# A change to a kernel

A Trainium2 kernel in raw Bass. Each change is traced through the code before it is run; then its result is given, and at the end why.

## The inputs

From the reference program:

~~~python
kernel_name = 'mk_hybrid_d1_jaxref_r8_d1f7bb'
~~~

The reference program's inputs, by name, type and shape:

~~~text
L0_attn_a_x: float32 [32, 256, 128]
L0_attn_a_Wq: float32 [128, 128]
L0_attn_a_bq: float32 [128]
L0_attn_a_Wk: float32 [128, 128]
L0_attn_a_bk: float32 [128]
L0_attn_a_Wv: float32 [64, 128]
L0_attn_a_bv: float32 [64]
L0_attn_a_Wqv: float32 [512, 128]
L0_attn_a_bqv: float32 [512]
L0_attn_a_Ws: float32 [1, 40]
L0_attn_a_bs: float32 [1]
L0_attn_a_Wf: float32 [128, 128]
L0_attn_a_bf: float32 [128]
L0_attn_a_Wr1: float32 [256, 128]
L0_attn_a_br1: float32 [256]
L0_attn_a_Wr2: float32 [128, 256]
L0_attn_a_br2: float32 [128]
L0_attn_a_g1: float32 [128]
L0_attn_a_b1: float32 [128]
L0_attn_a_g2: float32 [128]
L0_attn_a_b2: float32 [128]
L0_attn_b_W_q: float32 [128, 128]
L0_attn_b_W_k: float32 [128, 128]
L0_attn_b_W_v: float32 [128, 128]
L0_attn_b_W_o: float32 [128, 128]
L0_attn_b_beta_param: float32 [16]
L0_ffn_W1: float32 [8, 512, 128]
L0_ffn_b1: float32 [8, 512]
L0_ffn_W2: float32 [8, 128, 512]
L0_ffn_b2: float32 [8, 128]
~~~

## The kernel

This version passes the check below. Parts that the changes do not touch are left out, as marked.

~~~python
import concourse.bass as bass
import concourse.mybir as mybir
from contextlib import ExitStack
F32 = mybir.dt.float32
BF16 = mybir.dt.bfloat16
ALU = mybir.AluOpType
ACT = mybir.ActivationFunctionType
AX = mybir.AxisListType
P = 128
NB, T = 32, 256
NT = T // P
H, HD, R, QK = 16, 8, 8, 32
RD = R * HD
NPART = 3
SROWS = NPART * NPART * HD
MROW = 96
KROWS = MROW + NPART
# ... lines 18 to 23 left out
def active(j, u, lag, total=NB):
    return not isinstance(j, int) or 0 <= 2 * j + u - lag < total
def pair(j, u, lag):
    return j + (u - lag) // 2, (u - lag) % 2
# ... lines 28 to 36 left out
def apart(eng, spare):
    eng.sem_inc(spare, 1)
# ... lines 39 to 41 left out
    def sem(name):
        return ctx.enter_context(nc.semaphore(f"{prefix}_{name}"))
    return sb, sem
def attention_a(nc, d):
    ctx = ExitStack()
    with ctx:
        def sb(name, shape, dt=F32):
            return ctx.enter_context(nc.sbuf_tensor(name, shape, dt))
        def sem(name):
            return ctx.enter_context(nc.semaphore(name))
# ... lines 52 to 83 left out
        parts = [sb(f"a_parts{i}", [P, 2, NPART, T], BF16) for i in range(2)]
        q_st = [sb(f"a_q_st{i}", [P, H, T], BF16) for i in range(2)]
# ... lines 86 to 89 left out
        mpart = sb("a_mpart", [P, NT, 2, NPART, H // 2], BF16)
        mt = [sb(f"a_mt{i}", [NPART * H // 2, T], BF16) for i in range(2)]
# ... lines 92 to 107 left out
        mt_ps = qk_ps[0:NPART * H // 2, 0:T // 2].bitcast(BF16)
        spare = sem("a_spare")
# ... lines 110 to 114 left out
        ffn_b_in = sem("a_ffn_b_in")
        ffn_in = [sem(f"a_ffn_in{i}") for i in range(2)]
        ffn_p = sem("a_ffn_p")
        ffn_d = sem("a_ffn_d")
        ffn_out = sem("a_ffn_out")
        blank = sem("a_blank")
        fold_p = sem("a_fold_p")
        folded = sem("a_folded")
        x_in = sem("a_x_in")
        stats_d = sem("a_stats_d")
        mv_d = sem("a_mv_d")
        norm_d = sem("a_norm_d")
        y_d = sem("a_y_d")
        z_d = sem("a_z_d")
        z_t = sem("a_z_t")
        xn_d = sem("a_xn_d")
        qk_p = sem("a_qk_p")
        qk_d = sem("a_qk_d")
        split_d = sem("a_split_d")
        parts_out = sem("a_parts_out")
        stack_in = [sem(f"a_stack_in{i}") for i in range(2)]
        v_p = sem("a_v_p")
        v_d = sem("a_v_d")
        score = sem("a_score")
        maxed = sem("a_maxed")
# ... lines 140 to 146 stand in the diff
        pv = sem("a_pv")
        ov_d = sem("a_ov_d")
        post = sem("a_post")
        cexp_d = sem("a_cexp_d")
        prod_d = sem("a_prod_d")
        ao_d = sem("a_ao_d")
# ... lines 153 to 162 stand in the diff
        N_LOAD, N_LOAD_V = 4, 8
        FOLD_AT = range(1, 1 + NG // 2)
        block = ctx.enter_context(nc.Block())
        @block.sync
        def _(sp):
            def load_weights():
                for dst, src in ((ident[:, :], d["ident"]), (cols[:, :], d["a_cols"]),
                                 (w_q[:, :], d["a_Wq"]), (w_k[:, :], d["a_Wk"])):
                    sp.dma_start(dst, src).then_inc(loaded, 16)
                for dst, src in ((w_v[:, 0:RD], d["a_Wv_t"]), (b_v[:, 0:RD], d["a_bv_b"]),
                                 (w_qv[:, :, :], d["a_Wqv"].rearrange("(c p) f -> p c f", p=P)),
                                 (w_vn[:, :], d["a_Wv"]),
                                 (s_qv[:, :, :], d["a_sel_qv"].rearrange("(c p) f -> p c f", p=P)),
                                 (s_v[:, :], d["a_sel_v"]),
                                 (b_qv[:, :, :], d["a_bqv_b"].rearrange("(c p) f -> p c f", p=P)),
                                 (b_vr[:, :], d["a_bv_r"])):
                    sp.dma_start(dst, src).then_inc(loaded_v, 16)
# ... lines 180 to 189 left out
                sp.wait_ge(ffn_d, q + 1)
                if q:
                    sp.wait_ge(ffn_out, q * 32)
                for c in range(2):
                    sp.dma_start(d["folded"].rearrange("(q g c) p f -> q c p g f", g=2, c=2)[q, c],
                                 ffn[q % 2][:, :, :]).then_inc(ffn_out, 16)
            def body(j, u):
                n = 2 * j + u
                i = u
                if active(j, u, -1):
                    if not isinstance(j, int) or n >= 1:
                        sp.wait_ge(z_d, n * NT)
                        apart(sp, spare)
                    if not isinstance(j, int) or n >= 0:
                        sp.wait_ge(x_in, (n + 1) * 16)
                        apart(sp, spare)
                    at = pair(j, u, -1)
# ... lines 207 to 222 stand in the diff
                    sp.wait_ge(y_out, n * 16)
                    apart(sp, spare)
                    at = pair(j, u, 0)
# ... lines 226 to 233 stand in the diff
                    sp.dma_start(parts_dram[i].rearrange("c p t -> p c t"),
                                 parts[i][:, :, :, :].rearrange("p q c t -> p (q c) t")).then_inc(parts_out, 16)
                if active(j, u, 0):
                    sp.wait_ge(parts_out, (n + 1) * 16)
                    apart(sp, spare)
                    if isinstance(j, int) and n < 2:
                        sp.wait_ge(zeros_d, 2 * (n + 1))
                    for half_ in range(2):
                        hs = slice(half_ * H // 2, (half_ + 1) * H // 2)
                        if not isinstance(j, int) or n >= 2:
                            sp.wait_ge(shifted, (n - 2) * H + (half_ + 1) * H // 2)
                            apart(sp, spare)
                        for a in range(NPART):
                            sp.dma_start(q_st[i][a * NPART * HD:(a + 1) * NPART * HD, hs, :],
                                         parts_dram[i, a].rearrange("(d h) t -> d h t", d=HD)[:, hs].unsqueeze(0)
                                         .broadcast_to([NPART, HD, H // 2, T])).then_inc(stack_in[half_], 16)
                        sp.dma_start(k_st[i][0:SROWS, hs, :],
# ... lines 251 to 258 stand in the diff
                    apart(sp, spare)
                    sp.wait_ge(ao_out, (n - 3) * 16)
                    apart(sp, spare)
                    sp.dma_start(ao_dram[at[0], at[1]], ao[1 - i][:, :, :]).then_inc(ao_out, 16)
                if isinstance(j, int) and n in FOLD_AT:
                    store_ffn(n - 1)
            pipeline(sp, body, ahead=1)
            sp.wait_ge(y_out, NB * 16)
            sp.wait_ge(ao_out, NB * 16)
            sp.wait_ge(ffn_out, NG * 16)
        @block.gpsimd
        def _(pool):
            pool.memset(half[:, :], -0.5).then_inc(half_d, 1)
            pool.wait_ge(half_d, 1)
            def body(j, u):
                n = 2 * j + u
                i = u
                if active(j, u, 3):
# ... lines 277 to 280 left out
                    pool.tensor_tensor(
                        prod[:, :, :].rearrange("p g (r e) -> p g r e", r=R),
                        ov[o][:, :, 0:RD].rearrange("p g (r e) -> p g r e", r=R),
                        wgt[:, :, :].unsqueeze(3).broadcast_to([P, H * NT, R, HD]), ALU.mult).then_inc(prod_d, 1)
# ... lines 285 to 314 left out
                if isinstance(j, int) and 0 <= n < 2:
                    pool.memset(k_st[i][MROW:P, :, :], 1.0).then_inc(ones_d, 1)
# ... lines 317 to 319 left out
        def _(act):
            act.wait_ge(loaded, N_LOAD * 16)
            act.mul(b_qs[:, :], cols[:, 0:1], HD ** -0.5).then_inc(folded, 1)
# ... lines 323 to 331 left out
            def body(j, u):
                n = 2 * j + u
                i = u
                for s in range(H):
# ... lines 336 to 339 left out
                    if s == 4 and active(j, u, 0):
                        act.wait_ge(qk_p, n + 1)
                        act.activation(qk[i][:, 0, :], qk_ps[:, 0:T], ACT.Identity, scale=HD ** -0.5,
                                       bias=b_qs[:, 0:1]).then_inc(qk_d, 1)
                        act.activation(qk[i][:, 1, :], qk_ps[:, T:2 * T], ACT.Identity,
                                       bias=cols[:, 1:2]).then_inc(qk_d, 1)
                    if s == 0 and isinstance(j, int) and n in FOLD_AT:
                        act.wait_ge(ffn_p, n)
                        if n > 2:
                            act.wait_ge(ffn_out, (n - 2) * 32)
                        act.copy(ffn[(n - 1) % 2][:, :, :].rearrange("p g f -> p (g f)"), zv_ps[:, :]
                                 ).then_inc(ffn_d, 1)
                    if s == 9 and isinstance(j, int) and n == 0:
                        values_weights()
                    for half_ in range(2):
                        if s == MT_AT[half_] and active(j, u, 1):
# ... lines 356 to 363 stand in the diff
                        act.wait_ge(shifted, b * H + h + 1)
                        if h >= 4 or not isinstance(j, int) or b >= 1:
                            act.wait_ge(pv, b * H + h - 3)
                        act.activation(prob[h % 4][:, :, :].rearrange("p a b -> p (a b)"), t_ps[h % 2][:, :],
                                       ACT.Exp).then_inc(exped, 1)
                    lag, g = (lag, h // 2 - 1) if h >= 2 else (lag + 1, H // 2 - 1)
                    b = n - lag
                    if h % 2 == 0 and active(j, u, lag):
                        act.wait_ge(pv, b * H + 2 * g + 2)
                        if g == 0 and (not isinstance(j, int) or b >= 2):
                            act.wait_ge(prod_d, b - 1)
                        act.copy(ov[(i + lag) % 2][:, 4 * g:4 * g + 4, :],
                                 o_ps[g % 2][:, 0:4 * VC].rearrange("p (g c) -> p g c", g=4)[:, :, 0:CQ]
                                 ).then_inc(ov_d, 1)
                    if s == 15 and active(j, u, 2):
                        act.wait_ge(post, (n - 2) * POST + 5)
# ... lines 380 to 384 left out
        def _(pe):
# ... lines 386 to 398 left out
            def fold(q):
# ... lines 400 to 402 left out
                pe.wait_ge(ffn_in[q % 2], (q // 2 + 1) * 32)
                for g in range(2):
                    at = 2 * g * P
                    for c in range(NI):
                        pe.matmul(zv_ps[:, at:at + P], w1[q % 2][:, g, c, :], w2[q % 2][:, g, c, :],
                                  start=c == 0, stop=c == NI - 1)
                    at += P
                    for c in range(NI):
                        pe.matmul(zv_ps[:, at:at + P], b1[:, 2 * q + g, c:c + 1].broadcast_to([P, P]),
                                  w2[q % 2][:, g, c, :], start=c == 0, stop=False)
                    mm = pe.matmul(zv_ps[:, at:at + P], one_row[:, :], b2[:, 2 * q + g, :], start=False, stop=True)
                mm.then_inc(ffn_p, 1)
            def body(j, u):
                n = 2 * j + u
                i = u
                def score_unit(s, t):
                    if s in S_AT and active(j, u, 1):
                        b, o, g = n - 1, 1 - i, S_AT.index(s)
                        if g % (H // 4) == 0 and t == 0:
                            pe.wait_ge(stack_in[g // (H // 4)], (b + 1) * 4 * 16)
                        w = 2 * g + t
                        if w >= 2 or not isinstance(j, int) or b >= 1:
                            pe.wait_ge(maxed, b * H + w - 1)
                        for hh in range(2):
                            mm = pe.matmul(s_ps[t][:, hh * T:(hh + 1) * T],
                                           q_st[o][0:MROW, 2 * g + hh, t * P:(t + 1) * P],
                                           k_st[o][0:MROW, 2 * g + hh, :], start=True, stop=True)
                        mm.then_inc(score, 1)
                for s in range(H):
                    if s == 0 and isinstance(j, int) and n in FOLD_AT:
                        pe.wait_ge(v_d, n)
                        fold(n - 1)
                    if s == 9 and isinstance(j, int) and n == 0:
                        values_weights()
                    if s == 1 and active(j, u, 0):
                        if isinstance(j, int) and n in FOLD_AT:
                            pe.wait_ge(ffn_d, n)
                        pe.wait_ge(z_d, (n + 1) * NT)
                        if not isinstance(j, int) or n >= 1:
# ... lines 442 to 445 left out
                    if s == 3 and active(j, u, 0):
                        pe.wait_ge(xn_d, n + 1)
                        if not isinstance(j, int) or n >= 2:
                            pe.wait_ge(mt_d, 2 * (n - 1))
# ... lines 450 to 456 left out
                    score_unit(s, 0)
                    for half_ in range(2):
                        if s == MT_AT[half_] and active(j, u, 1):
                            b = n - 1
                            pe.wait_ge(mp_d, b * MP + 4 * (half_ + 1))
                            pe.wait_ge(qk_d, min(n + 1, NB) * 2 if isinstance(j, int) else (n + 1) * 2)
                            if half_ or not isinstance(j, int) or b >= 1:
                                pe.wait_ge(mt_d, 2 * b + half_)
                            for t in range(NT):
                                mm = pe.transpose(mt_ps[:, t * P:(t + 1) * P],
                                                  mpart[:, t, half_, :, :].rearrange("p a h -> p (a h)"),
                                                  ident16[:, :])
                            mm.then_inc(mt_p, 1)
                    lag, h = (1, s - OFF) if s >= OFF else (2, s + H - OFF)
                    if active(j, u, lag):
                        b, o = n - lag, (i + lag) % 2
# ... lines 473 to 479 stand in the diff
                            mm = pe.matmul(t_ps[h % 2][:, c * T:(c + 1) * T],
                                           k_st[o][0:KROWS, h, c * P:(c + 1) * P], q_st[o][0:KROWS, h, :],
                                           start=True, stop=True)
                        mm.then_inc(shifted, 1)
                    score_unit(s, 1)
                    lag, h = (lag, h - 1) if h else (lag + 1, H - 1)
                    if active(j, u, lag):
                        b, o = n - lag, (i + lag) % 2
                        g = h // 2
                        pe.wait_ge(exped, b * H + h + 1)
                        if h == 0:
                            pe.wait_ge(v_d, b + 1)
                        if h % 2 == 0 and (g >= 2 or not isinstance(j, int) or b >= 1):
                            pe.wait_ge(ov_d, b * (H // 2) + g - 1)
                        for t in range(NT):
                            for c in range(NT):
# ... lines 496 to 501 left out
        def _(dve):
            def stack_zeros(i):
                dve.memset(k_st[i][64:MROW, :, :], 0.0).then_inc(zeros_d, 1)
                dve.memset(q_st[i][64:MROW, :, :], 0.0).then_inc(zeros_d, 1)
# ... lines 506 to 511 left out
            def body(j, u):
# ... lines 513 to 524 left out
                def split_max(half_, k):
                    b = n - 1
                    hs = slice(half_ * H // 2, (half_ + 1) * H // 2)
                    high, mid, low = (mpart[:, :, half_, c, :] for c in range(NPART))
                    if k:
                        dve.wait_ge(mp_d, b * MP + 4 * half_ + k)
                    else:
                        dve.wait_ge(maxed, b * H + 8 * (half_ + 1))
                        if later(2):
                            dve.wait_ge(mt_p, 2 * (b - 1) + half_ + 1)
                    step = (lambda: dve.tensor_copy(high, nmax[:, :, hs]),
                            lambda: dve.tensor_tensor(nrest[:, :, hs], nmax[:, :, hs], high, ALU.subtract),
                            lambda: dve.tensor_copy(mid, nrest[:, :, hs]),
                            lambda: dve.tensor_tensor(low, nrest[:, :, hs], mid, ALU.subtract))[k]
# ... lines 539 to 562 left out
                def weigh(k, b, o):
                    def wide(a):
                        return a[:, :].unsqueeze(2).broadcast_to([P, H * NT, R])
# ... lines 566 to 574 left out
                    step = (
                        lambda: dve.reciprocal(inv[:, :], ov[o][:, :, CS]),
                        lambda: dve.tensor_tensor(comp[:, :, :], ov[o][:, :, CC:CS], wide(inv), ALU.mult),
                        lambda: dve.tensor_tensor(
                            by_head(comp2), by_head(comp), vp[o][:, :, CQ:CQ + H].rearrange("p i h -> p h i")
                            .unsqueeze(3).broadcast_to([P, H, NT, R]), ALU.add),
# ... lines 581 to 620 left out
                if active(j, u, 0):
# ... lines 622 to 627 left out
                    dve.tensor_tensor(vp[i][:, :, :], zv_ps[:, 0:NT * VC].rearrange("p (i c) -> p i c", i=NT),
                                      b_v[:, :].unsqueeze(1).broadcast_to([P, NT, VC]), ALU.add).then_inc(v_d, 1)
# ... lines 630 to 632 left out
def dense(nc, d):
    ctx = ExitStack()
    with ctx:
        sb, sem = memory(nc, ctx, "b")
# ... lines 637 to 649 left out
        yb, z, on = two("yb", [P, C, P]), two("z", [P, C, P]), two("on", [P, C * P])
# ... lines 651 to 656 left out
        spare = sem("spare")
# ... lines 658 to 680 left out
        has = lambda j, u, lag: active(j, u, lag, NU)
        later = lambda j, n, k: not isinstance(j, int) or n >= k
# ... lines 683 to 685 left out
        def _(sp):
# ... lines 687 to 694 left out
            def body(j, u):
                n, i = 2 * j + u, u
                if has(j, u, -1):
                    at = pair(j, u, -1)
# ... lines 699 to 715 left out
                if has(j, u, 1):
                    at = pair(j, u, 1)
# ... lines 718 to 726 left out
                if has(j, u, 3):
                    sp.wait_ge(x2_d, n - 2)
                    apart(sp, spare)
                    at = pair(j, u, 3)
# ... lines 731 to 736 left out
        def _(pool):
# ... lines 738 to 746 left out
            rows = lambda a: a[:, :].unsqueeze(1).broadcast_to([P, C, P])
            def body(j, u):
# ... lines 749 to 754 left out
                if has(j, u, 2):
# ... lines 756 to 762 left out
                    pool.tensor_tensor(xb[i][:, :, :], x1[i][:, :, :],
                                       wc[i][:, 1, :].unsqueeze(1).broadcast_to([P, C, P]), ALU.add
# ... lines 765 to 919 left out
def attention_b(nc, d):
    ctx = ExitStack()
    with ctx:
        sb, sem = memory(nc, ctx, "c")
        SEG = 64
        NS = T // SEG
        HV = H * HD
        MW = HV + H
        VP = 2 * 2 * (HD + 1)
        WIN = 96
        VW = VP * (H // 2 - 1) + WIN
        ST = 8
# ... lines 932 to 951 left out
        parts = two("parts", [P, 2, NPART, T], BF16)
        q_st, k_st = two("q_st", [P, H, T], BF16), two("k_st", [P, H, T], BF16)
# ... lines 954 to 963 left out
        mpart = sb("mpart", [P, NT, 2, NPART, H // 2], BF16)
        mt = [sb(f"mt{i}", [NPART * H // 2, T], BF16) for i in range(2)]
        prob = [sb(f"prob{i}", [P, T]) for i in range(4)]
        dinv, ad = sb("dinv", [P, NT, H]), sb("ad", [P, NT, P])
        at_b = sb("at", [P, T])
        xt, x3, xb, x4 = (two(a, [P, NT, P]) for a in ("xt", "x3_", "xb", "x4_"))
        z4, z4t = sb("z4", [P, NT, P]), sb("z4t", [P, T])
        bank = [ctx.enter_context(nc.psum_tensor(f"c_bank{i}", [P, 512], F32)) for i in range(6)]
        ps_a, ps_b, ps_c, s_ps = *bank[0:3], bank[3:5]
        t_ps = bank[5][:, 0:T]
        o_ps = ctx.enter_context(nc.psum_tensor("c_o_bank", [P, NT, 512], F32))
        mt_ps = ps_a[0:NPART * H // 2, 0:T // 2].bitcast(BF16)
        spare, loaded, loaded_late = sem("spare"), sem("loaded"), sem("loaded_late")
        const_d, beta_d = sem("const_d"), sem("beta_d")
        mask_d = sem("mask_d")
        zeros_d, ones_d = sem("zeros_d"), sem("ones_d")
        x_in, xt_in, wc_in = sem("x_in"), sem("xt_in"), sem("wc_in")
        stat_d = [sem(f"stat_d{i}") for i in range(2)]
        mv_d = [sem(f"mv_d{i}") for i in range(2)]
        norm_d = [sem(f"norm_d{i}") for i in range(2)]
        z_d, zt_p, zt_d = sem("z_d"), sem("zt_p"), sem("zt_d")
        kq_p, kq_d = sem("kq_p"), sem("kq_d")
        pn_d, nexp_d, sg_d = sem("pn_d"), sem("nexp_d"), sem("sg_d")
        split_d, parts_out = sem("split_d"), sem("parts_out")
        stack_in = [sem(f"stack_in{i}") for i in range(2)]
        vs_p = sem("vs_p")
        vs_d = sem("vs_d")
        v_d = sem("v_d")
        sk_p, sk_d = sem("sk_p"), sem("sk_d")
        mem_p = sem("mem_p")
        mz_d = sem("mz_d")
        read_p = sem("read_p")
        read_d = sem("read_d")
# ... lines 997 to 1003 stand in the diff
        at_p, at_d = sem("at_p"), sem("at_d")
        wo_p, x3_d, xb_d = sem("wo_p"), sem("x3_d"), sem("xb_d")
        z4_d, z4_p, z4t_d, g_p, x4_d, x4_out = (sem(a) for a in ("z4_d", "z4_p", "z4t_d", "g_p", "x4_d", "x4_out"))
        USES_A = [(at_d, 2, 3), (kq_d, 2, 0), (mt_d, 2, 1)]
        USES_B = [(zt_d, 1, 0), (x3_d, 1, 3), (vs_d, 2, 0), (z4t_d, 1, 3), (x4_d, 1, 3)]
        def free(eng, uses, k, j, u):
            n = 2 * j + u
            if not isinstance(j, int):
                s, per, lag = uses[k - 1]
                eng.wait_ge(s, (n - lag - (k == 0) + 1) * per)
                return
            for m, (s, per, lag) in enumerate(uses):
                done = min(n - lag - (m >= k) + 1, NB)
                if done > 0:
                    eng.wait_ge(s, done * per)
# ... lines 1019 to 1027 stand in the diff
                                                                        e=HD + 1)[:, :, :, p]
        def turn(s):
            return (1, s - OFF) if s >= OFF else (2, s + ST - OFF)
        def before(lag, g):
            return (lag, g - 1) if g else (lag + 1, ST - 1)
        block = ctx.enter_context(nc.Block())
        @block.sync
        def _(sp):
            def load_weights():
                for dst, src in ((ident[:, :], d["ident"]),
                                 (w_kq[:, :, :].rearrange("p a f -> p (a f)"), d["b_Wkq_t"]),
                                 (w_v[:, :], d["b_Wv_t"])):
                    sp.dma_start(dst, src).then_inc(loaded, 16)
                for dst, src in ((causal32[:, :], d["causal"]), (diag[:, :], d["diag"]), (w_o[:, :], d["b_Wo_t"]),
                                 (beta[:, 0:1], d["b_beta"])):
# ... lines 1043 to 1054 stand in the diff
                        sp.wait_ge(x_in, (n + 2) * 16)
                        apart(sp, spare)
                    if later(j, n, 0):
                        sp.wait_ge(z_d, (n + 1) * NT)
                        apart(sp, spare)
                    sp.dma_start(x[i][:, :, :], x_dram[at[0], at[1]]).then_inc(x_in, 16)
                if isinstance(j, int) and n == -2:
                    load_weights()
                if active(j, u, 2):
                    at = pair(j, u, 2)
                    sp.wait_ge(xt_in, (n - 2) * 16)
                    apart(sp, spare)
                    sp.wait_ge(wc_in, (n - 2) * 16)
                    apart(sp, spare)
                    if later(j, n, 4):
                        sp.wait_ge(x3_d, n - 3)
                        apart(sp, spare)
                        sp.wait_ge(g_p, n - 3)
                        apart(sp, spare)
                        sp.wait_ge(xb_d, n - 3)
                        apart(sp, spare)
                    sp.dma_start(xt[i][:, :, :], x_dram[at[0], at[1]]).then_inc(xt_in, 16)
                    sp.dma_start(wc[i][:, :, :].rearrange("p a f -> p (a f)"), wc_dram[at[0]]).then_inc(wc_in, 16)
                def stack(h2):
                    hs = slice(h2 * H // 2, (h2 + 1) * H // 2)
                    if later(j, n, 2):
                        sp.wait_ge(shifted, (n - 2) * ST + (h2 + 1) * ST // 2)
                        apart(sp, spare)
                    for a in range(NPART):
                        sp.dma_start(q_st[i][a * NPART * HD:(a + 1) * NPART * HD, hs, :],
                                     parts_dram[i, NPART + a].rearrange("(d h) t -> d h t", d=HD)[:, hs]
                                     .unsqueeze(0).broadcast_to([NPART, HD, H // 2, T])
                                     ).then_inc(stack_in[h2], 16)
                    sp.dma_start(k_st[i][0:SROWS, hs, :],
                                 parts_dram[i, 0:NPART].rearrange("c (d h) t -> (c d) h t", d=HD)[:, hs]
                                 .unsqueeze(0).broadcast_to([NPART, NPART * HD, H // 2, T])
                                 ).then_inc(stack_in[h2], 16)
                if active(j, u, 0):
                    sp.wait_ge(split_d, (n + 1) * SPLIT)
                    apart(sp, spare)
                    sp.dma_start(parts_dram[i].rearrange("c p t -> p c t"),
                                 parts[i][:, :, :, :].rearrange("p q c t -> p (q c) t")).then_inc(parts_out, 16)
                    sp.wait_ge(parts_out, (n + 1) * 16)
                    apart(sp, spare)
# ... lines 1099 to 1108 stand in the diff
                    sp.wait_ge(x4_d, n - 2)
                    apart(sp, spare)
                    sp.wait_ge(x4_out, (n - 3) * 16)
                    apart(sp, spare)
                    sp.dma_start(out_dram[at[0], at[1]], x4[1 - i][:, :, :]).then_inc(x4_out, 16)
            pipeline(sp, body, ahead=2)
            sp.wait_ge(x4_out, NB * 16)
        @block.gpsimd
        def _(pool):
            def const(k, ins):
                ins.then_inc(const_d, 1)
                pool.wait_ge(const_d, k)
            def value_consts(i):
                const(3 + 7 * i, pool.memset(uv[i][:, :, :], 0.0))
                const(4 + 7 * i, pool.memset(uv[i][0:SEG, :, HV:MW], 1.0))
                const(5 + 7 * i, pool.memset(vb[i][:, :, :], 0.0))
                for t in range(NT):
                    for h2 in range(2):
                        const(6 + 7 * i + 2 * t + h2, pool.memset(value_part(vb[i], t, h2)[:, :, :, HD:], 1.0))
            const(1, pool.memset(half[:, :], -0.5))
            const(2, pool.memset(skn[:, :, :], 0.0))
            def stack_ones(i):
                pool.memset(k_st[i][MROW:P, :, :], 1.0).then_inc(ones_d, 1)
# ... lines 1132 to 1138 left out
            def body(j, u):
                n, i = 2 * j + u, u
                if active(j, u, 1):
                    b, o = n - 1, 1 - i
                    pool.wait_ge(vs_d, 2 * (b + 1))
                    if later(j, b, 2):
                        pool.wait_ge(pv, (b - 1) * ST)
                    apart(pool, spare)
                    for k in range(VD):
                        t, h2 = k // 2, k % 2
                        pool.tensor_scalar(value_part(vb[o], t, h2)[:, :, :, 0:HD],
                                           vs[h2 * SEG:(h2 + 1) * SEG, 2 * t:2 * t + 2, :].rearrange(
                                               "k s (g a e) -> k s g a e", a=2, e=HD)[:, :, :, h2],
# ... lines 1152 to 1181 left out
                if active(j, u, 3):
# ... lines 1183 to 1186 left out
                    pool.tensor_tensor(xb[1 - i][:, :, :], x3[1 - i][:, :, :],
                                       wc[1 - i][:, 1, :].unsqueeze(1).broadcast_to([P, NT, P]), ALU.add
# ... lines 1189 to 1201 left out
        def _(act):
            act.wait_ge(loaded, N_LOAD * 16)
            act.copy(ident16[:, :], ident[:, :]).then_inc(mask_d, 1)
            def masks():
                act.wait_ge(loaded_late, N_LATE * 16)
                act.copy(causal[:, :].rearrange("p (c f) -> p c f", c=4),
                         causal32[:, 0:P].unsqueeze(1).broadcast_to([P, 4, P])).then_inc(mask_d, 1)
                act.copy(causal_t[:, :].rearrange("p (c f) -> p c f", c=NS),
                         causal32[:, P:].unsqueeze(1).broadcast_to([P, NS, SEG])).then_inc(mask_d, 1)
                act.activation(bexp[:, :], beta[:, 0:1], ACT.Exp, scale=-1.0).then_inc(beta_d, 1)
            def body(j, u):
                n, i = 2 * j + u, u
                for s in range(ST):
                    lag, g = turn(s)
                    if active(j, u, lag):
                        b = n - lag
                        act.wait_ge(shifted, b * ST + g + 1)
                        if g >= 4 or later(j, b, 1):
                            act.wait_ge(pv, b * ST + g - 3)
# ... lines 1221 to 1236 left out
                    if s == 0 and active(j, u, 0):
                        act.wait_ge(zt_p, n + 1)
                        act.copy(zt[i][:, :, :, :], ps_b[:, 0:T].rearrange("p (s t) -> p s t", s=NS).unsqueeze(2)
                                 .broadcast_to([P, NS, 2, SEG])).then_inc(zt_d, 1)
                    if s == 1 and active(j, u, 0):
                        act.wait_ge(kq_p, n + 1)
                        act.copy(kq[i][:, 0, :], ps_a[:, 0:T]).then_inc(kq_d, 1)
                        act.mul(kq[i][:, 1, :], ps_a[:, T:2 * T], HD ** -0.5).then_inc(kq_d, 1)
                    if s == 3 and active(j, u, 0):
                        act.wait_ge(vs_p, n + 1)
                        if later(j, n, 2):
                            act.wait_ge(mem_p, (n - 1) * 3)
                        else:
                            act.wait_ge(const_d, 9 + 7 * n)
                        act.copy(uv[i][0:SEG, :, 0:HV], ps_b[0:SEG, 0:(NS - 1) * P].rearrange("p (s f) -> p s f", f=P)
                                 ).then_inc(vs_d, 1)
                        if later(j, n, 1):
                            act.wait_ge(v_d, n * VD)
                        act.copy(vs[:, :, :].rearrange("p s f -> p (s f)"), ps_b[:, :]).then_inc(vs_d, 1)
                        act.wait_ge(pn_d, (n + 1) * 2)
                        if later(j, n, 1):
                            act.wait_ge(sg_d, n)
                        act.activation(nexp[:, :, :], neg[:, :, :], ACT.Exp).then_inc(nexp_d, 1)
                    for h2 in range(2):
                        if s == MT_AT[h2] and active(j, u, 1):
# ... lines 1262 to 1273 stand in the diff
                        act.copy(z4t[:, :], ps_b[:, 0:T]).then_inc(z4t_d, 1)
                if isinstance(j, int) and n == 0:
                    masks()
            pipeline(act, body, ahead=1)
        @block.tensor
        def _(pe):
            pe.wait_ge(loaded, N_LOAD * 16)
            def body(j, u):
                n, i = 2 * j + u, u
                o = 1 - i
                for s in range(ST):
                    lag, g = turn(s)
                    if active(j, u, lag):
                        b, st = n - lag, (i + lag) % 2
# ... lines 1288 to 1294 stand in the diff
                        for c in range(NS):
                            cs = slice(c * SEG, (c + 1) * SEG)
                            for hh in range(2):
                                mm = pe.matmul(t_ps[hh * SEG:(hh + 1) * SEG, cs],
                                               k_st[st][0:KROWS, 2 * g + hh, cs], q_st[st][0:KROWS, 2 * g + hh, cs],
                                               start=False, stop=True, skip_group_check=True)
                        mm.then_inc(shifted, 1)
                    if s in S_AT and active(j, u, 1):
                        b = n - 1
                        q = S_AT.index(s)
                        if isinstance(b, int) and b == 0 and q == 0:
                            pe.wait_ge(mask_d, 3)
                        if q % 2 == 0:
                            pe.wait_ge(stack_in[q // 2], (b + 1) * 4 * 16)
                        for t in range(NT):
                            w = 2 * q + t
                            ts = slice(t * P, (t + 1) * P)
                            if w >= 2 or later(j, b, 1):
                                pe.wait_ge(maxed, b * ST + w - 1)
                            pe.matmul(s_ps[t][:, :], ident16[:, :], causal[:, :], start=True, stop=True)
                            for c in range(4):
                                h = 4 * q + c
                                mm = pe.matmul(s_ps[t][:, c * P:(c + 1) * P], q_st[o][0:MROW, h, ts],
                                               k_st[o][0:MROW, h, ts], start=False, stop=True,
                                               skip_group_check=True)
                            mm.then_inc(score, 1)
                    if s == 0 and active(j, u, 1):
                        b = n - 1
                        pe.wait_ge(sg_d, b + 1)
                        if later(j, b, 1):
                            pe.wait_ge(read_d, b * 9)
                        apart(pe, spare)
                        for c in range(NS - 1):
# ... lines 1328 to 1336 left out
                    if active(j, u, lag):
                        b, st = n - lag, (i + lag) % 2
                        pe.wait_ge(exped, b * ST + g + 1)
# ... lines 1340 to 1403 left out
                    for h2 in range(2):
                        if s == MT_AT[h2] and active(j, u, 1):
                            b = n - 1
                            pe.wait_ge(mp_d, b * MP + 4 * (h2 + 1))
                            if h2:
                                pe.wait_ge(mt_d, 2 * b + 1)
# ... lines 1410 to 1415 left out
                            mm.then_inc(mt_p, 1)
# ... lines 1417 to 1427 left out
        def _(dve):
            def stack_zeros(i):
                dve.memset(k_st[i][64:MROW, :, :], 0.0).then_inc(zeros_d, 1)
                dve.memset(q_st[i][64:MROW, :, :], 0.0).then_inc(zeros_d, 1)
# ... lines 1432 to 1452 left out
            def body(j, u):
                n, i = 2 * j + u, u
                o = 1 - i
                def split_max(h2, k):
                    b = n - 1
                    hs = slice(h2 * H // 2, (h2 + 1) * H // 2)
                    high, mid, low = (mpart[:, :, h2, c, :] for c in range(NPART))
                    if k:
                        dve.wait_ge(mp_d, b * MP + 4 * h2 + k)
                    else:
                        dve.wait_ge(maxed, b * ST + 4 * (h2 + 1))
                        if later(j, b, 1):
                            dve.wait_ge(mt_p, 2 * (b - 1) + h2 + 1)
                    step = (lambda: dve.tensor_copy(high, nmax[:, :, hs]),
                            lambda: dve.tensor_tensor(nrest[:, :, hs], nmax[:, :, hs], high, ALU.subtract),
                            lambda: dve.tensor_copy(mid, nrest[:, :, hs]),
                            lambda: dve.tensor_tensor(low, nrest[:, :, hs], mid, ALU.subtract))[k]
                    step().then_inc(mp_d, 1)
                def reduce_unit(q, t):
                    b = n - 1
                    w = 2 * q + t
                    dve.wait_ge(score, b * ST + w + 1)
# ... lines 1475 to 1491 left out
                def read(c, k):
# ... lines 1493 to 1504 left out
                    elif k == 2:
                        dve.tensor_tensor(by_head(am[o][:, c, :]), by_head(ps_c[:, 0:HV]),
                                          dr[:, c, :].unsqueeze(2).broadcast_to([P, H, HD]), ALU.mult
# ... lines 1508 to 1513 left out
                for s in range(ST):
# ... lines 1515 to 1576 left out
                    if s == 7 and active(j, u, 2):
                        b = n - 2
                        dve.wait_ge(pv, (b + 1) * ST)
                        if later(j, b, 1):
                            dve.wait_ge(at_p, b)
                        out = [o_ps[h2 * SEG:(h2 + 1) * SEG, :, 0:VP * H // 2].rearrange(
                            "q t (g s a e) -> q t g s a e", s=2, a=2, e=HD + 1)[:, :, :, h2] for h2 in range(2)]
                        by_pair = lambda a, h2: a[h2 * SEG:(h2 + 1) * SEG, :, :].rearrange(
                            "q t (g a) -> q t g a", a=2)
                        for h2 in range(2):
                            dve.reciprocal(by_pair(dinv, h2), out[h2][:, :, :, :, HD]).then_inc(ad_d, 1)
                        dve.wait_ge(ad_d, AD * b + 2)
                        for h2 in range(2):
                            for t in range(NT):
                                dve.tensor_tensor(
                                    ad[h2 * SEG:(h2 + 1) * SEG, t, :].rearrange("q (g a e) -> q g a e", a=2, e=HD),
                                    out[h2][:, t, :, :, 0:HD],
                                    by_pair(dinv, h2)[:, t].unsqueeze(3).broadcast_to([SEG, H // 2, 2, HD]),
# ... lines 1595 to 1603 left out
def laid_out(I):
# ... lines 1605 to 1608 left out
    on_rows = lambda v: np.broadcast_to(v, (P, v.shape[0]))
    dh = np.arange(P).reshape(H, HD).T.ravel()
    ws = a("Ws")[0]
    sel_qv = np.zeros((H, QK, H), np.float32)
    sel_v = np.zeros((R, HD, R), np.float32)
# ... lines 1614 to 1620 left out
    diag = np.concatenate([(t % H)[:, None] == (t // HD)[None], (t % H)[:, None] == np.arange(H)[None]], 1)
    out = {
        "x": a("x"),
        "a_Wq": a("Wq")[dh].T, "a_Wk": a("Wk")[dh].T, "a_Wv_t": a("Wv").T, "a_Wv": a("Wv"), "a_Wqv": a("Wqv"),
        "a_bv_b": on_rows(a("bv")), "a_bv_r": np.broadcast_to(a("bv")[:, None], (RD, P)),
        "a_bqv_b": np.broadcast_to(a("bqv")[:, None], (QK * H, P)),
        "a_sel_qv": sel_qv.reshape(QK * H, H), "a_sel_v": sel_v.reshape(RD, R),
        "a_cols": np.stack([a("bq")[dh], a("bk")[dh], a("g1"), a("b1"), np.broadcast_to(a("bs"), P)], 1),
# ... lines 1629 to 1634 left out
        "b_Wv_t": b("W_v").T, "b_Wo_t": b("W_o").T, "b_beta": np.repeat(b("beta_param"), HD)[:, None],
# ... lines 1636 to 1640 left out
SCRATCH = {
    "a_parts_dram": ((2, 2 * NPART, P, T), BF16), "a_m_dram": ((2, 2, NPART * H // 2, T), BF16),
    "c_parts_dram": ((2, 2 * NPART, P, T), BF16), "c_m_dram": ((2, 2, NPART * H // 2, T), BF16),
# ... lines 1644 to 1660 left out
~~~

## The check

Each version is built for the chip and then run in the instruction-level simulator with its race detector on. The run must end, and the outputs must be finite and agree with the reference within bounds. A version can fail by a data race, a semaphore race, a deadlock, NaN or inf, wrong values, a read of memory that it has not written, or a refusal by the build. The simulator fills memory that was never written with NaN and refuses most reads of bytes that still belong to an earlier tile.

## Change 1, to the kernel above

~~~diff
--- before.py
+++ after.py
@@ -140,7 +140,6 @@
         mp_d = sem("a_mp_d")
         mt_p = sem("a_mt_p")
         mt_d = sem("a_mt_d")
-        mt_out = sem("a_mt_out")
         m_in = [sem(f"a_m_in{i}") for i in range(2)]
         shifted = sem("a_shifted")
         exped = sem("a_exped")
@@ -153,10 +152,10 @@
         y_out = sem("a_y_out")
         ao_out = sem("a_ao_out")
         parts_dram = d["a_parts_dram"]
-        m_dram = d["a_m_dram"]
         pairs = lambda a: a.rearrange("(j u) (i p) f -> j u p i f", u=2, p=P)
         x_dram, y_dram, ao_dram = pairs(d["x"]), pairs(d["y"]), pairs(d["ao"])
         SPLIT, NORM, MP, POST = 4, 7, 8, 9
+        MI = NPART * 16
         OFF = 11
         S_AT = (1, 2, 3, 4, 6, 7, 8, 9)
         MT_AT = (6, 11)
@@ -207,16 +206,6 @@
                     sp.dma_start(x[1 - i][:, :, :], x_dram[at[0], at[1]]).then_inc(x_in, 16)
                 if isinstance(j, int) and n == -1:
                     load_weights()
-                def shift_rows(half_):
-                    b, o = n - 1, 1 - i
-                    sp.wait_ge(mt_d, 2 * b + half_ + 1)
-                    apart(sp, spare)
-                    sp.dma_start(m_dram[o, half_], mt[half_][:, :]).then_inc(mt_out, 16)
-                    sp.wait_ge(mt_out, (2 * b + half_ + 1) * 16)
-                    apart(sp, spare)
-                    hs = slice(half_ * H // 2, (half_ + 1) * H // 2)
-                    sp.dma_start(q_st[o][MROW:KROWS, hs, :],
-                                 m_dram[o, half_].rearrange("(a h) t -> a h t", a=NPART)).then_inc(m_in[half_], 16)
                 if active(j, u, 0):
                     sp.wait_ge(y_d, (n + 1) * NT)
                     apart(sp, spare)
@@ -226,8 +215,6 @@
                     sp.dma_start(y_dram[at[0], at[1]], y[i][:, :, :]).then_inc(y_out, 16)
                 if isinstance(j, int) and n + 1 in FOLD_AT:
                     load_ffn(n)
-                if active(j, u, 1):
-                    shift_rows(0)
                 if active(j, u, 0):
                     sp.wait_ge(split_d, (n + 1) * SPLIT)
                     apart(sp, spare)
@@ -251,8 +238,6 @@
                                      parts_dram[i, NPART:2 * NPART].rearrange("c (d h) t -> (c d) h t", d=HD)[:, hs]
                                      .unsqueeze(0).broadcast_to([NPART, NPART * HD, H // 2, T])
                                      ).then_inc(stack_in[half_], 16)
-                if active(j, u, 1):
-                    shift_rows(1)
                 if active(j, u, 3):
                     at = pair(j, u, 3)
                     sp.wait_ge(ao_d, (n - 2) * NT)
@@ -356,8 +341,14 @@
                             b = n - 1
                             act.wait_ge(mt_p, 2 * b + half_ + 1)
                             if not isinstance(j, int) or b >= 1:
-                                act.wait_ge(mt_out, (2 * b + half_ - 1) * 16)
+                                act.wait_ge(m_in[half_], b * MI)
                             act.copy(mt[half_][:, :], mt_ps).then_inc(mt_d, 1)
+                            act.wait_ge(mt_d, 2 * b + half_ + 1)
+                            hs = slice(half_ * H // 2, (half_ + 1) * H // 2)
+                            for a in range(NPART):
+                                act.dma_start(q_st[1 - i][MROW + a:MROW + a + 1, hs, :],
+                                              mt[half_][a * H // 2:(a + 1) * H // 2, :].unsqueeze(0)
+                                              ).then_inc(m_in[half_], 16)
                     lag, h = (1, s - OFF) if s >= OFF else (2, s + H - OFF)
                     b = n - lag
                     if active(j, u, lag):
@@ -473,7 +464,7 @@
                         if isinstance(b, int) and b < 2 and h == 0:
                             pe.wait_ge(ones_d, b + 1)
                         if h % (H // 2) == 0:
-                            pe.wait_ge(m_in[h // (H // 2)], (b + 1) * 16)
+                            pe.wait_ge(m_in[h // (H // 2)], (b + 1) * MI)
                         if h >= 2 or not isinstance(j, int) or b >= 1:
                             pe.wait_ge(exped, b * H + h - 1)
                         for c in range(NT):
@@ -997,7 +988,7 @@
         u_d = sem("u_d")
         score, maxed = sem("score"), sem("maxed")
         mp_d = sem("mp_d")
-        mt_p, mt_d, mt_out = sem("mt_p"), sem("mt_d"), sem("mt_out")
+        mt_p, mt_d = sem("mt_p"), sem("mt_d")
         m_in = [sem(f"m_in{i}") for i in range(2)]
         shifted, exped, pv = sem("shifted"), sem("exped"), sem("pv")
         ad_d = sem("ad_d")
@@ -1019,9 +1010,10 @@
         later = lambda j, b, k: not isinstance(j, int) or b >= k
         pairs = lambda a: a.rearrange("(j u) (i p) f -> j u p i f", u=2, p=P)
         x_dram, out_dram, wc_dram = pairs(d["x2"]), pairs(d["out"]), d["folded"]
-        parts_dram, m_dram = d["c_parts_dram"], d["c_m_dram"]
+        parts_dram = d["c_parts_dram"]
         flat = lambda a: a[:, :, :].rearrange("p c f -> p (c f)")
         N_LOAD, N_LATE, SPLIT, MP, AD, VD = 3, 4, 4, 8, 6, 4
+        MI = NPART * 16
         MT_AT = (3, 7)
         def value_part(a, t, p):
             return a[p * SEG:(p + 1) * SEG, t, 0:VP * H // 2].rearrange("k (g s a e) -> k s g a e", s=2, a=2,
@@ -1043,12 +1035,6 @@
                     sp.dma_start(dst, src).then_inc(loaded_late, 16)
             def body(j, u):
                 n, i = 2 * j + u, u
-                def shift_rows(h2):
-                    b, o = n - 1, 1 - i
-                    sp.wait_ge(mt_out, (2 * b + h2 + 1) * 16)
-                    apart(sp, spare)
-                    sp.dma_start(q_st[o][MROW:KROWS, h2 * H // 2:(h2 + 1) * H // 2, :],
-                                 m_dram[o, h2].rearrange("(a h) t -> a h t", a=NPART)).then_inc(m_in[h2], 16)
                 if active(j, u, -2):
                     at = pair(j, u, -2)
                     if later(j, n, -1):
@@ -1099,10 +1085,6 @@
                     if isinstance(j, int) and n < 2:
                         sp.wait_ge(zeros_d, 2 * (n + 1))
                     stack(0)
-                if active(j, u, 1):
-                    shift_rows(0)
-                    shift_rows(1)
-                if active(j, u, 0):
                     stack(1)
                 if active(j, u, 3):
                     at = pair(j, u, 3)
@@ -1262,12 +1244,13 @@
                             b = n - 1
                             act.wait_ge(mt_p, 2 * b + h2 + 1)
                             if later(j, b, 1):
-                                act.wait_ge(mt_out, (2 * b + h2 - 1) * 16)
+                                act.wait_ge(m_in[h2], b * MI)
                             act.copy(mt[h2][:, :], mt_ps).then_inc(mt_d, 1)
                             act.wait_ge(mt_d, 2 * b + h2 + 1)
-                            if h2 or later(j, b, 1):
-                                act.wait_ge(mt_out, (2 * b + h2) * 16)
-                            act.dma_start(m_dram[1 - i, h2], mt[h2][:, :]).then_inc(mt_out, 16)
+                            for a in range(NPART):
+                                act.dma_start(q_st[1 - i][MROW + a:MROW + a + 1, h2 * H // 2:(h2 + 1) * H // 2, :],
+                                              mt[h2][a * H // 2:(a + 1) * H // 2, :].unsqueeze(0)
+                                              ).then_inc(m_in[h2], 16)
                     if s == 5 and active(j, u, 3):
                         b = n - 3
                         act.wait_ge(z4_p, b + 1)
@@ -1288,7 +1271,7 @@
                         if isinstance(b, int) and b < 2 and g == 0:
                             pe.wait_ge(ones_d, b + 1)
                         if g % (ST // 2) == 0:
-                            pe.wait_ge(m_in[g // (ST // 2)], (b + 1) * 16)
+                            pe.wait_ge(m_in[g // (ST // 2)], (b + 1) * MI)
                         if g >= 1 or later(j, b, 1):
                             pe.wait_ge(exped, b * ST + g)
                         pe.matmul(t_ps, ident16[:, :], causal_t[:, :], start=True, stop=True)
~~~

### Trace

1. Hunks in order.
- A: `mt_out` and `m_dram` go, and `MI = NPART * 16` = 48 arrives.
- A, SP: `shift_rows` and its two calls go, with their waits on `mt_d` and `mt_out`.
- A, ACT: the guard before `act.copy(mt[half_])` becomes `m_in[half_] >= b * MI`. A wait on `mt_d` and three DMAs from `mt[half_]` to `q_st[1 - i]` rows 96, 97 and 98 follow the copy.
- A, PE: the `m_in` threshold goes from 16 to 48 per block.
- B: the same names go, SP loses `shift_rows`, and `stack(1)` now directly follows `stack(0)`. ACT's DRAM store becomes three SBUF-to-SBUF DMAs, and the PE threshold becomes 48 per block.

2. Names. `mt_out` was used in `shift_rows`, the ACT guards and B's store, and every printed use is removed. `m_dram` likewise. `SCRATCH` still lists `a_m_dram` and `c_m_dram`; an entry that nothing uses does no visible harm. `MI` is defined in both functions before the engine blocks. `NPART` is a module constant.

3. Semaphore counts. Each half issues three DMAs of 16, so 48 per block.
- b=0: PE waits for `m_in[0]` >= 48.
- b=1: ACT waits for 48 before the copy, and PE for 96.
- b=31: ACT waits for 1488, and PE for 1536.

Can block b+1's increments help meet PE's wait for block b? ACT waits for `(b+1) * MI` before it copies or issues anything for block b+1 on that half. At most three DMAs are in flight on one semaphore, and every wait asks for their full sum. The Trainium skill's DMA page warns of partial counts from transfers sharing a semaphore; here no wait takes an intermediate value. The two halves use different semaphores.

4. Reuse of `mt[half_]`. The DMAs of block b-1 read it, and ACT's copy of block b overwrites it. `act.wait_ge(m_in[half_], b * MI)` needs all 3b DMAs of that half complete. At b=0 there is no earlier reader, and the guard is skipped.

5. Do the DMAs see the copied values? Queue order alone would not give that. `act.wait_ge(mt_d, 2 * b + half_ + 1)` stands between: ACT is the only incrementer, once per copy. For b=0, half 0 needs 1 and half 1 needs 2; for b=5, 11 and 12. The wait is met exactly by the copy just issued.

6. Overwrite of `q_st[o]` rows 96 to 98 while block b-2 is still being read. SP formerly issued this write. Take A, body n=10, b=9, o=1, whose previous user is block 7. At s=6 ACT has already passed s=5: lag 2, h=5+16-11=10, block 8, `shifted` >= 8*16+11 = 139. All of block 7 needs 128, so its reads are finished. For half 1 at s=11 the last shifted wait is from s=10, block 8, h=15, value 144. The first reuse, b=2 in body 3, has s=5 on block 1: 27, against the 16 needed for block 0. That is ordered as well.

7. The same in B. `OFF` is in a part left out. PE's shift matmuls for a step stand before its transpose, and half 0 is transposed at s=3, so the printed order fits an `OFF` above 3. ACT at s=0 of body n then waits on block n-2 with `shifted` above (n-2)*8, which covers block n-3, the previous user of `q_st[1 - i]`. Steps 1 to 3 only raise that.

8. Other writers of `q_st`. The stack DMAs write partitions 0 to 71, since `SROWS` = 3*3*8 = 72. `stack_zeros` writes 64 to 95, ordered by `zeros_d`. The new DMAs write 96, 97 and 98, disjoint from all of these. Score matmuls read `0:MROW`, so they do not touch the m rows. The shift matmuls read `0:KROWS` = 99 rows, each half after its `m_in` wait. Rows 96 to 98 are therefore written before their first read.

9. Deadlock in A. Body n: PE transposes half 0 at s=6, ACT copies and issues. At s=11 PE transposes half 1, then waits for `m_in[0]`, whose DMAs ACT issued at s=6. ACT at s=11 issues half 1 before its wait on `shifted` for h=0. PE wants `m_in[1]` at h=8, which is s=3 of the next body. The last block, b=31, runs its half DMAs in body 32 and its h=8 wait in body 33. No cycle.

10. SP order in B. Body n now does parts out, `stack(0)`, `stack(1)`. `stack(1)` waits for `shifted` >= (n-2)*8+8, the end of block n-2. Those shifts need `m_in` of block n-2, issued by ACT in body n-1, and stacks issued earlier. Neither sits behind SP's current wait. Moving `stack(1)` under the same `active(j, u, 0)` keeps the trips equal: 32 stacks per half. In A the removed `mt_d` waits guarded only the removed DMAs; the stack DMAs keep `parts_out` and `shifted`.

11. Operands. The destination `q_st[...][96+a:97+a, hs, :]` is [1, 8, 256] bf16, with the partition in dim 0. The source `mt[half_][a*8:(a+1)*8, :].unsqueeze(0)` is also [1, 8, 256], bf16, no cast, both sides in SBUF. ACT is an HWDGE issuer, and B already issued a DMA there. Order: `mpart` was flattened `(a h)`, so rows a*8 to a*8+7 are part a's heads of this half, landing in row 96+a at heads hs. That matches the old `(a h) t -> a h t`.

12. Does the source's shape break an addressing rule? After `unsqueeze(0)` the leading dim has count 1 and the eight partitions are in dim 1. The Trainium skill's DMA rules say that an SBUF-side pattern whose non-leading dim steps partitions builds but is mis-addressed, running on along one partition. Read strictly, the DMA would take 2048 elements from a row 256 long, overrunning `mt`. The leading dim here is of size one, however, and the page's example has a real leading partition dim. The DMA page's split goes by the slowest dim that is not size 1. The skill does not say whether a size-1 leading dim is dropped before addressing. With flat indexing or with the unit dim dropped, the eight rows are read correctly. This stays open and is the main risk.

13. Weighing. Ordering, counts, reuse and liveness all close on printed lines. The riskiest new access is the partition-to-row DMA; its data order is closed by `act.wait_ge(mt_d, 2 * b + half_ + 1)` and the overwrite by ACT's earlier `shifted` wait. Its unit leading dim is not fully settled; if taken strictly, an out-of-bounds or foreign read would be met first. The forecast leans to a pass.

Verdict before the run: it passes the check (chance of passing: 66 in 100).

### Result

The version was refused by the build.

~~~text
ValueError: I-1024: neuron-cc cannot compile the DMA traced at kernel.py:349. Its source access pattern on a_mt0 is [[1, 1], [128, 16], [1, 128]] ([step, count] in elements, after Bass reshaped it to match the other side), starting at element 0. Dim 0 has a step of 1, but dim 0 on SB visits partitions, which are 256 elements apart in this tensor. To stay inside one partition, make that partition dim 0 with a count of 1 and put the steps in later dims, for example tile[p : p + 1, :].rearrange("o (a b) -> o a b", b=...). To visit several partitions, step a multiple of 256 elements, or issue one DMA for each step of dim 0.
  line 1643, in kernel: return run_bass_kernel_spmd(nc, [arrays], core_ids=[0]).results[0]["out"]
~~~

## Trying a fix

Step 12 found it: `unsqueeze(0)` supplies the message's count-1, step-1 dim 0 on `a_mt0`, against its 256-element partition step. Attention B's copy repeats the slip. One DMA per source row makes the partition dim 0 on both sides, with `MI` counting 24 DMAs: 384.

~~~diff
--- before.py
+++ after.py
@@ -156,5 +156,5 @@
         x_dram, y_dram, ao_dram = pairs(d["x"]), pairs(d["y"]), pairs(d["ao"])
         SPLIT, NORM, MP, POST = 4, 7, 8, 9
-        MI = NPART * 16
+        MI = NPART * (H // 2) * 16
         OFF = 11
         S_AT = (1, 2, 3, 4, 6, 7, 8, 9)
@@ -345,9 +345,8 @@
                             act.copy(mt[half_][:, :], mt_ps).then_inc(mt_d, 1)
                             act.wait_ge(mt_d, 2 * b + half_ + 1)
-                            hs = slice(half_ * H // 2, (half_ + 1) * H // 2)
-                            for a in range(NPART):
-                                act.dma_start(q_st[1 - i][MROW + a:MROW + a + 1, hs, :],
-                                              mt[half_][a * H // 2:(a + 1) * H // 2, :].unsqueeze(0)
-                                              ).then_inc(m_in[half_], 16)
+                            for r in range(NPART * H // 2):
+                                a, h = divmod(r, H // 2)
+                                act.dma_start(q_st[1 - i][MROW + a:MROW + a + 1, half_ * H // 2 + h, :],
+                                              mt[half_][r:r + 1, :]).then_inc(m_in[half_], 16)
                     lag, h = (1, s - OFF) if s >= OFF else (2, s + H - OFF)
                     b = n - lag
@@ -1014,5 +1013,5 @@
         flat = lambda a: a[:, :, :].rearrange("p c f -> p (c f)")
         N_LOAD, N_LATE, SPLIT, MP, AD, VD = 3, 4, 4, 8, 6, 4
-        MI = NPART * 16
+        MI = NPART * (H // 2) * 16
         MT_AT = (3, 7)
         def value_part(a, t, p):
@@ -1248,8 +1247,8 @@
                             act.copy(mt[h2][:, :], mt_ps).then_inc(mt_d, 1)
                             act.wait_ge(mt_d, 2 * b + h2 + 1)
-                            for a in range(NPART):
-                                act.dma_start(q_st[1 - i][MROW + a:MROW + a + 1, h2 * H // 2:(h2 + 1) * H // 2, :],
-                                              mt[h2][a * H // 2:(a + 1) * H // 2, :].unsqueeze(0)
-                                              ).then_inc(m_in[h2], 16)
+                            for r in range(NPART * H // 2):
+                                a, h = divmod(r, H // 2)
+                                act.dma_start(q_st[1 - i][MROW + a:MROW + a + 1, h2 * H // 2 + h, :],
+                                              mt[h2][r:r + 1, :]).then_inc(m_in[h2], 16)
                     if s == 5 and active(j, u, 3):
                         b = n - 3
~~~

Each source is now one row `r:r + 1` and each destination one head of one row, both [1, 256], so no later dim steps partitions. The 24 transfers write every m-row element once. `MI` carries 384 per block into all waits, ending at 12288 for block 31. The new risks are that larger count and a race that the build error hid, in the ACT-side overwrite of `q_st`. Neither is contradicted by a printed line, so a pass is more likely than not. Chance of passing: 77 in 100.

The patched version failed with a semaphore race.

~~~text
SemaphoreRace: SP (I-113) increments semaphore 128:a_stack_in1 from 64 to 80 and is not ordered after PE (I-2510)'s wait for it >= 64, which can be met by SP (I-87) (incremented it to 16), SP (I-88) (incremented it to 32), SP (I-89) (incremented it to 48), SP (I-90) (incremented it to 64) and also by SP (I-88) (incremented it to 32), SP (I-89) (incremented it to 48), SP (I-90) (incremented it to 64) and this update: on hardware the wait may pass after either.
~~~

### A second try, on top of the first

The access-pattern refusal is gone; a fault it hid now shows. In A, SP's I-113 is likely block 1's first half-1 stack, taking `a_stack_in1` from 64 to 80. PE waits for block 0's 64 at `g == 4`, s=6 of body 1, before transposing half 0. The removed `shift_rows(0)` made SP wait for the `mt_d` behind that transpose, ordering later stacks after PE's wait. `shifted` covers only block n-2, `qk_p` only s=3. Removing `shift_rows` set this off; in B, `stack(1)` lost its `mt_out` waits likewise. A repair can order block n's increments after PE's wait or after the increments it counts. SP's own wait for `n * 4 * 16` gives the second, adding no cross-engine wait.

~~~diff
--- before.py
+++ after.py
@@ -228,4 +228,6 @@
                     for half_ in range(2):
                         hs = slice(half_ * H // 2, (half_ + 1) * H // 2)
+                        sp.wait_ge(stack_in[half_], n * 4 * 16)
+                        apart(sp, spare)
                         if not isinstance(j, int) or n >= 2:
                             sp.wait_ge(shifted, (n - 2) * H + (half_ + 1) * H // 2)
@@ -1063,4 +1065,6 @@
                 def stack(h2):
                     hs = slice(h2 * H // 2, (h2 + 1) * H // 2)
+                    sp.wait_ge(stack_in[h2], n * 4 * 16)
+                    apart(sp, spare)
                     if later(j, n, 2):
                         sp.wait_ge(shifted, (n - 2) * ST + (h2 + 1) * ST // 2)
~~~

Block n's stacks now start only after all 64n increments of the earlier blocks on that half, so none can stand in for one that PE's wait counted. SP waits only for its own issued DMAs, and for 0 at n=0, so no deadlock arises. The remaining risk is another order that `shift_rows` supplied, in left-out lines such as `load_ffn`, or a race in ACT's `q_st` writes, which the run had not reached. Chance of passing: 80 in 100.

The patched version passed the check.

The pass confirms both cures together; nothing ran on a chip, and B's hunks were not tested alone. The first patch issues 24 DMAs per half instead of three. In A, h=15 of block n-2 stands at s=10 of body n, after PE's wait at s=6, so the `shifted` wait already gives the order from n=2 on, and SP's new half-1 wait is needed only at n=1. Whether B needs its new wait rests on `OFF` and `S_AT`, which are left out there. "`qk_p` only s=3" rests on left-out lines.

## Why change 1 failed

The Trainium skill's DMA page takes partitions from dim 0 alone. The build refused this pattern for dim 0's own step, 1 element where a partition is 256, although the count of that dim is 1. Before the change, `mt[half_][:, :]` kept its partitions in dim 0, and `(a h)` was regrouped only on the DRAM side.

The second rule is about counts. An increment that a wait did not count is safe when ordered after that wait or after the increments it counted. The DMAs of block 1's second half were ordered after neither. `shift_rows(0)` had supplied the first kind of order; SP's own wait supplies the second.

On a chip. The build refuses this version, so no program exists and nothing reaches a chip.

The trace in hindsight. Step 12 reached the faulty pattern and the 2048-element run, then left it open over whether a unit leading dim is dropped, and step 13 leaned to a pass. `unsqueeze(0)` visibly moved the partitions out of dim 0, against the rule that the step itself named. That should have outweighed a hope that the unit dim is dropped.

Step 10 was also wrong that A's removed `mt_d` waits "guarded only the removed DMAs"; the second run showed the race that they had prevented. From block 2 on, the `shifted` waits still give the order: the matmuls for h=7 and h=15 of block n-2 stand at s=2 and s=10 of body n, after PE's waits for block n-1's `stack_in` halves at s=1 and s=6. Block 1 skips the `shifted` wait, and its second half had no other such order. Step 3 tested shared counts only for `m_in`, so step 13 was wrong that ordering and counts "close on printed lines". The patched version adds the missing wait on SP.

To carry over. When a DRAM bounce becomes an SBUF-to-SBUF DMA, check that dim 0 of each side is the partition dim with a whole-row step after any `unsqueeze`. For each wait removed with the bounce, also check which later DMAs on the same queue it held back.
